# Two conditional residual linear layers merged into one matrix per batch

A Trainium2 kernel in raw Bass, and a series of changes to it. Each change is traced through the code, then its result is given.

For each of eight batches the kernel builds the layer matrices W0 (mixed experts times a mask) and W1 (base plus low-rank product) with their residual identities, multiplies them into one matrix M, and applies M and a combined bias to x. The operands of the low-rank, merge and apply products are split into a high and a low f32r part, so each such product is three groups of TensorE matmuls accumulated in PSUM; the expert mixing and one bias product use fp32 directly. TensorE runs the products; VectorE and ScalarE evacuate the banks and add the biases; they and GpSimd form the splits, and GpSimd and VectorE add the identities. The sync queue carries most loads and all stores, and the ScalarE queue carries the other two loads. Slots in `W1`, `W0_hi`, `M_hi`, `x_hi` and `out_sb` are reused cyclically, and the PSUM tensors `ps_out`, `ps_merge` and `ps_lora` serve several stages; counting semaphores raised by the producing instructions order all of it.

## The reference

~~~python
import numpy as np
import jax
import jax.numpy as jnp
def _softmax(x, axis=-1):
    return jax.nn.softmax(x, axis=axis)
def _gelu(x):
    return jax.nn.gelu(x, approximate=True)
def _silu(x):
    return jax.nn.silu(x)
def _sigmoid(x):
    return jax.nn.sigmoid(x)
def _layernorm(x, axis=-1, eps=1e-05):
    m = jnp.mean(x, axis=axis, keepdims=True)
    v = jnp.var(x, axis=axis, keepdims=True)
    return (x - m) / jnp.sqrt(v + eps)
def _scatter_add(tgt, idx, src, axis=0):
    return tgt.at[idx].add(src)
def _segment_sum(src, seg, n):
    return jax.ops.segment_sum(src, seg, n)
kernel_name = 'mk_cond_resid_d2_seqx_r4_ebd33e'
def setup_inputs(seed: int=0):
    np.random.seed(seed)
    _w = jnp.asarray
    def _rec_inputs():
        import jax
        import jax.numpy as jnp
        _rk = jax.random.key(seed)
        x = 7.22e-05 + 1 * jax.random.normal(jax.random.fold_in(_rk, 1), (8, 512, 256), jnp.float32)
        _lenS = 512 - jax.random.randint(jax.random.fold_in(_rk, 7), (8,), 0, max(1, 512 // 4) + 1, jnp.int32)
        _lenS2 = 512 - jax.random.randint(jax.random.fold_in(_rk, 8), (8,), 0, max(1, 512 // 4) + 1, jnp.int32)
        cond_8 = jax.random.uniform(jax.random.fold_in(_rk, 11), (8, 8), jnp.float32, 0.0, 0.999837)
        return (x, cond_8)
    x, cond_8 = _rec_inputs()
    def _L0_cond_setup():
        import jax, jax.numpy as jnp
        import numpy as np
        key = jax.random.key(seed)
        k1, k2, k3, k4, k5 = jax.random.split(key, 5)
        B, N, T, O, G = (32, 64, 256, 256, 8)
        x = jax.random.normal(k1, (B, N, T), dtype=jnp.float32)
        y = jax.random.uniform(k2, (B, G), dtype=jnp.float32)
        weight = jax.random.normal(k3, (G, O, T), dtype=jnp.float32) * (1.0 / np.sqrt(T))
        mask = jax.random.uniform(k4, (O, T), dtype=jnp.float32)
        bias = jax.random.normal(k5, (O,), dtype=jnp.float32)
        return {'x': x, 'y': y, 'weight': weight, 'mask': mask, 'bias': bias}
    _L0_cond_all = _L0_cond_setup()
    _L0_cond_in = {k: v for k, v in _L0_cond_all.items() if k in ('weight', 'mask', 'bias')}
    del _L0_cond_all
    def _L1_cond_setup():
        import jax, jax.numpy as jnp
        import numpy as np
        R = 16
        ALPHA = 32.0
        SCALING = ALPHA / R
        key = jax.random.key(seed)
        ks = jax.random.split(key, 6)
        B, T, C, O, E = (16, 375, 256, 256, 8)
        x = jax.random.normal(ks[0], (B, T, C), dtype=jnp.float32)
        w = jax.random.uniform(ks[1], (B, E), dtype=jnp.float32)
        W_base = jax.random.normal(ks[2], (O, C), dtype=jnp.float32) * 0.02
        b_base = jax.random.normal(ks[3], (O,), dtype=jnp.float32) * 0.02
        As = jax.random.normal(ks[4], (E, R, C), dtype=jnp.float32) * 0.02
        Bs = jax.random.normal(ks[5], (E, O, R), dtype=jnp.float32) * 0.02
        return {'x': x, 'w': w, 'W_base': W_base, 'b_base': b_base, 'As': As, 'Bs': Bs}
    _L1_cond_all = _L1_cond_setup()
    _L1_cond_in = {k: v for k, v in _L1_cond_all.items() if k in ('W_base', 'b_base', 'As', 'Bs')}
    del _L1_cond_all
    return {'x': x, 'cond_8': cond_8, 'L0_cond_weight': _L0_cond_in['weight'], 'L0_cond_mask': _L0_cond_in['mask'], 'L0_cond_bias': _L0_cond_in['bias'], 'L1_cond_W_base': _L1_cond_in['W_base'], 'L1_cond_b_base': _L1_cond_in['b_base'], 'L1_cond_As': _L1_cond_in['As'], 'L1_cond_Bs': _L1_cond_in['Bs']}
def reference(x, cond_8, L0_cond_weight, L0_cond_mask, L0_cond_bias, L1_cond_W_base, L1_cond_b_base, L1_cond_As, L1_cond_Bs):
    import jax
    import jax.numpy as jnp
    def _L0_cond_ref(x, y, weight, mask, bias):
        import jax, jax.numpy as jnp
        import numpy as np
        masked_w = weight * mask[None, :, :]
        w_bot = jnp.einsum('bg,got->bot', y, masked_w)
        return jnp.einsum('bnt,bot->bno', x, w_bot) + bias
    def _L1_cond_ref(x, w, W_base, b_base, As, Bs):
        import jax, jax.numpy as jnp
        import numpy as np
        R = 16
        ALPHA = 32.0
        SCALING = ALPHA / R
        out = jnp.einsum('btc,oc->bto', x, W_base) + b_base
        h = jnp.einsum('btc,erc->bter', x, As)
        lora = jnp.einsum('bter,eor,be->bto', h, Bs, w)
        return out + lora * SCALING
    x = x + _L0_cond_ref(x, cond_8, L0_cond_weight, L0_cond_mask, L0_cond_bias)
    x = x + _L1_cond_ref(x, cond_8, L1_cond_W_base, L1_cond_b_base, L1_cond_As, L1_cond_Bs)
    return x
_drawn_inputs = setup_inputs
def setup_inputs(seed=0):
    import zlib
    import numpy as np
    out = dict(_drawn_inputs(seed))
    spreads = {}
    factors = {'L1_cond_b_base': 5.545}
    for name, (base, spread) in spreads.items():
        noise = np.random.default_rng([zlib.crc32(name.encode()), seed]).standard_normal(out[name].shape)
        drawn = base * np.exp(spread * noise) if base else spread * noise
        out[name] = jnp.asarray(drawn.astype(out[name].dtype))
    for name, factor in factors.items():
        out[name] = (out[name] * factor).astype(out[name].dtype)
    return out
~~~

## The kernel

This version passes the check below.

~~~python
import concourse.bass as bass
from concourse import mybir
from contextlib import ExitStack
def conditional_residual_kernel(nc: bass.Bass, head: bass.AP, rest: bass.AP, packs: bass.AP, factors_A: bass.AP,
                                factors_B: bass.AP,
                                base: bass.AP, rows: bass.AP, xT: bass.AP, outT: bass.AP):
    f32 = mybir.dt.float32
    f32r = mybir.dt.float32r
    bf16 = mybir.dt.bfloat16
    ALU = mybir.AluOpType
    ACT = mybir.ActivationFunctionType
    P = 128
    NB, _, XW = xT.shape
    NT = 2
    TOK = XW // NT
    C = base.shape[1] // NT
    H = P
    NG = 8
    TB = P // NG
    KQ = 2
    TQ = KQ * TB
    NQ = C // TQ
    MIXW = P
    EXPW = KQ * C
    PACKW = EXPW + NT * TQ
    SCALING = 32.0 / 16
    SINGLE = 4
    XBUF = 4
    W1BUF = 4
    WARM = 28
    assert packs.shape == (NQ - 1, P, PACKW)
    OB0, OB1, OA, OBT = NB, NB + NT, NB + 2 * NT, NB + 2 * NT + C
    cut = MIXW + C
    with ExitStack() as ctx:
        def sb(name, shape, dt=f32):
            return ctx.enter_context(nc.sbuf_tensor(name, shape, dt))
        def pb(name, shape):
            return ctx.enter_context(nc.psum_tensor(name, shape, f32))
        def sem(name):
            return ctx.enter_context(nc.semaphore(name))
        packs_sb = sb("packs_sb", [P, MIXW + NQ * PACKW])
        mix = packs_sb[:, 0:MIXW]
        def pack(q):
            at = MIXW + q * PACKW
            return (packs_sb[:, at:at + EXPW].rearrange("p (k c) -> p k c", k=KQ),
                    packs_sb[:, at + EXPW:at + PACKW].rearrange("p (j t) -> p j t", j=NT))
        lora_sb = sb("lora_sb", [P, OBT + C])
        cond_er = lora_sb[:, 0:NB]
        bias0 = lora_sb[:, OB0:OB0 + NT]
        bias1 = lora_sb[:, OB1:OB1 + NT]
        A_er = lora_sb[:, OA:OA + C]
        B_er = lora_sb[:, OBT:OBT + C]
        base_sb = sb("base_sb", [P, NT, C])
        rows_sb = sb("rows_sb", [P, NT + 1, C])
        base_rows = rows_sb[:, 0:NT, :]
        bias0_row = rows_sb[:, NT, :]
        x_sb = sb("x_sb", [P, NB, NT, TOK])
        warm = sb("warm", [P, 128], bf16)
        table_sb = sb("table_sb", [P, 1])
        ident = sb("ident", [P, P])
        row_products = sb("row_products", [P, C])
        A_bias0 = sb("A_bias0", [P, 1])
        bias_sum = sb("bias_sum", [P, NT])
        base_bias0 = sb("base_bias0", [P, NT])
        low_bias = sb("low_bias", [P, NB])
        bias_sb = sb("bias_sb", [P, NT, NB])
        A_hi = sb("A_hi", [P, C], f32r)
        A_lo = sb("A_lo", [P, C], f32r)
        B_hi = sb("B_hi", [P, NB, C], f32r)
        B_lo = sb("B_lo", [P, NB, C], f32r)
        W1 = sb("W1", [P, W1BUF, NT, C])
        W1_hi = sb("W1_hi", [P, W1BUF, NT, C], f32r)
        W1_lo = sb("W1_lo", [P, W1BUF, NT, C], f32r)
        W0 = sb("W0", [P, NB, NT, C])
        W0_hi = sb("W0_hi", [P, 2, NT, C], f32r)
        W0_lo = sb("W0_lo", [P, 2, NT, C], f32r)
        M_hi = sb("M_hi", [P, 2, NT, C], f32r)
        M_lo = sb("M_lo", [P, 2, NT, C], f32r)
        def diagonal(b):
            return W0[:, b].rearrange("p j (k c) -> p (j k) c", k=NT)[:, 0:2 * NT:NT + 1, :]
        x_hi = sb("x_hi", [P, XBUF, NT, TOK], f32r)
        x_lo = sb("x_lo", [P, XBUF, NT, TOK], f32r)
        out_sb = sb("out_sb", [P, 2, NT, TOK])
        ps_out = [pb(f"ps_out{i}", [P, TOK]) for i in range(2 * NT)]
        ps_merge = [pb(f"ps_merge{i}", [P, NT, C]) for i in range(2)]
        ps_lora = [pb(f"ps_lora{i}", [P, NT, C]) for i in range(2)]
        ps_mix = ps_out
        ps_first = ps_lora + ps_merge
        ps_last = ps_lora[0][:, 0, :]
        ps_bias = ps_out[3][:, 0:NT * NB].rearrange("p (j b) -> p j b", j=NT)
        ps_row = ps_out[3][:, C:2 * C]
        mix_in, lora_arrived, base_in, rows_in = sem("mix_in"), sem("lora_arrived"), sem("base_in"), sem("rows_in")
        B_arrived = sem("B_arrived")
        pack_in = [sem(f"pack_in{q}") for q in range(NQ)]
        x_in = [sem(f"x_in{b}") for b in range(NB)]
        warm_set, ident_zero, ident_done = sem("warm_set"), sem("ident_zero"), sem("ident_done")
        base_done, dots_done, low_done, fixed_done = sem("base_done"), sem("dots_done"), sem("low_done"), sem("fixed_done")
        row_done, bias_mm, bias_done, bhi_done, blo_done = sem("row_done"), sem("bias_mm"), sem("bias_done"), sem("bhi_done"), sem("blo_done")
        ahi_done, alo_done = sem("ahi_done"), sem("alo_done")
        lora_mm, w1_done, w1hi_done, w1lo_done = sem("lora_mm"), sem("w1_done"), sem("w1hi_done"), sem("w1lo_done")
        mix_mm, w0_done, w0hi_done, w0lo_done = sem("mix_mm"), sem("w0_done"), sem("w0hi_done"), sem("w0lo_done")
        ramp_hi, ramp_first, ramp_lo = sem("ramp_hi"), sem("ramp_first"), sem("ramp_lo")
        eye_first, eye_second, eye_done = sem("eye_first"), sem("eye_second"), sem("eye_done")
        merge_mm, mhi_done, mlo_done = sem("merge_mm"), sem("mhi_done"), sem("mlo_done")
        xhi_done, xlo_done = sem("xhi_done"), sem("xlo_done")
        apply_mm = sem("apply_mm")
        out_done = [sem(f"out_done{j}") for j in range(NT)]
        last_done = sem("last_done")
        stored = [[sem(f"stored{i}{j}") for j in range(NT)] for i in range(2)]
        block = ctx.enter_context(nc.Block())
        @block.sync
        def _(sp):
            sp.dma_start(lora_sb[:, 0:OBT], factors_A).then_inc(lora_arrived, 16)
            sp.dma_start(packs_sb[:, 0:cut], head).then_inc(mix_in, 16)
            sp.dma_start(packs_sb[:, cut:MIXW + PACKW], rest).then_inc(pack_in[0], 16)
            for q in range(1, NQ):
                at = MIXW + q * PACKW
                sp.dma_start(packs_sb[:, at:at + PACKW], packs[q - 1]).then_inc(pack_in[q], 16)
            for b in range(NB):
                sp.dma_start(x_sb[:, b], xT[b].rearrange("p (j n) -> p j n", j=NT)).then_inc(x_in[b], 16)
                if b == 0:
                    sp.dma_start(rows_sb[:, :, :], rows.rearrange("p (j c) -> p j c", j=NT + 1)).then_inc(rows_in, 16)
            for b in range(NB):
                for j in range(NT):
                    if b < NB - 1 or j < NT - 1:
                        sp.wait_ge(out_done[j], b + 1)
                        sp.dma_start(outT[b, j], out_sb[:, b % 2, j, :]).then_inc(stored[b % 2][j], 16)
            sp.wait_ge(last_done, 1)
            sp.dma_start(outT[NB - 1, 1, :, 0:TOK // 2],
                         out_sb[:, 1, 1, 0:TOK // 2]).then_inc(stored[1][1], 16)
            sp.wait_ge(out_done[1], NB)
            sp.dma_start(outT[NB - 1, 1, :, TOK // 2:TOK],
                         out_sb[:, 1, 1, TOK // 2:TOK]).then_inc(stored[1][1], 16)
            for i in range(2):
                for j in range(NT):
                    sp.wait_ge(stored[i][j], 16 * (NB // 2 + (i == 1 and j == 1)))
        @block.gpsimd
        def _(pool):
            pool.memset(ident[:, :], 0.0).then_inc(ident_zero, 1)
            pool.wait_ge(ident_zero, 1)
            pool.affine_select(out=ident[:, :], in_=ident[:, :], compare_op=ALU.not_equal, fill=1.0,
                               base=0, pattern=[[-1, P]], channel_multiplier=1).then_inc(ident_done, 1)
            pool.wait_ge(ident_done, 1)
            pool.wait_ge(base_in, 16)
            for j in range(NT):
                diag = base_sb[:, j, j * P:(j + 1) * P]
                pool.tensor_tensor(diag, diag, ident[:, :], ALU.add).then_inc(base_done, 1)
            def w1_lo(b):
                pool.wait_ge(w1hi_done, b + 1)
                if b >= W1BUF:
                    pool.wait_ge(merge_mm, b - W1BUF + 1)
                pool.tensor_tensor(W1_lo[:, b % W1BUF], W1[:, b % W1BUF], W1_hi[:, b % W1BUF].bitcast(f32),
                                   ALU.subtract).then_inc(w1lo_done, 1)
            def w0_lo(b):
                pool.wait_ge(w0hi_done, b - 1)
                pool.wait_ge(merge_mm, b - 1)
                pool.tensor_tensor(W0_lo[:, b % 2], W0[:, b], W0_hi[:, b % 2].bitcast(f32),
                                   ALU.subtract).then_inc(w0lo_done, 1)
            def eye(b):
                pool.tensor_tensor(diagonal(b), diagonal(b), ident[:, :].unsqueeze(1).to_broadcast([P, NT, P]),
                                   ALU.add).then_inc(eye_done, 1)
            w1_lo(0)
            w1_lo(1)
            w1_lo(2)
            pool.wait_ge(w0_done, NQ // 2)
            pool.tensor_tensor(W0[:, 0:2, 0, 0:H], W0[:, 0:2, 0, 0:H], ident[:, :].unsqueeze(1).to_broadcast([P, 2, P]),
                               ALU.add).then_inc(eye_first, 1)
            pool.wait_ge(ramp_hi, 1)
            pool.tensor_tensor(W0_lo[:, :, :, 0:H], W0[:, 0:2, :, 0:H], W0_hi[:, :, :, 0:H].bitcast(f32),
                               ALU.subtract).then_inc(ramp_first, 1)
            w1_lo(3)
            pool.wait_ge(w0_done, NQ)
            pool.wait_ge(xlo_done, 1)
            eye(2)
            eye(3)
            w0_lo(2)
            eye(4)
            w0_lo(3)
            for b in range(4, NB):
                if b + 1 < NB:
                    eye(b + 1)
                w0_lo(b)
                w1_lo(b)
        @block.scalar
        def _(act):
            def b_hi(b):
                nc.scalar.activation(B_hi[:, b], B_er, ACT.Copy,
                                     scale=cond_er[:, b:b + 1]).then_inc(bhi_done, 1)
            def w1_hi(b):
                act.wait_ge(w1_done, b + 1 if b < SINGLE else b // 2 * 2 + 2)
                if b >= W1BUF:
                    act.wait_ge(merge_mm, b - W1BUF + 1)
                nc.scalar.activation(W1_hi[:, b % W1BUF], W1[:, b % W1BUF], ACT.Copy).then_inc(w1hi_done, 1)
            def w0_hi(b):
                act.wait_ge(eye_done, b - 1)
                act.wait_ge(merge_mm, b - 1)
                nc.scalar.activation(W0_hi[:, b % 2], W0[:, b], ACT.Copy).then_inc(w0hi_done, 1)
            def m_hi(b):
                act.wait_ge(merge_mm, b + 1)
                if b >= 2:
                    act.wait_ge(apply_mm, 2 * (b - 1))
                nc.scalar.activation(M_hi[:, b % 2], ps_merge[b % 2][:, :, :], ACT.Copy).then_inc(mhi_done, 1)
            def split_x_hi(b):
                act.wait_ge(x_in[b], 16)
                if b >= XBUF:
                    act.wait_ge(apply_mm, 2 * (b - XBUF + 1))
                nc.scalar.activation(x_hi[:, b % XBUF], x_sb[:, b], ACT.Copy).then_inc(xhi_done, 1)
            def out0(b):
                act.wait_ge(apply_mm, 2 * b + 1)
                if b == 0:
                    act.wait_ge(bias_done, 1)
                if b >= 2:
                    act.wait_ge(stored[b % 2][0], 16 * (b // 2))
                nc.scalar.activation(out_sb[:, b % 2, 0, :], ps_out[b % 2 * NT][:, :], ACT.Identity,
                                     bias=bias_sb[:, 0, b:b + 1]).then_inc(out_done[0], 1)
            act.dma_start(lora_sb[:, OBT:OBT + C], factors_B).then_inc(B_arrived, 16)
            act.wait_ge(warm_set, 1)
            nc.scalar.activation(table_sb[:, :], warm[:, 0:1], ACT.Copy)
            act.dma_start(base_sb[:, :, :], base.rearrange("p (j o) -> p j o", j=NT)).then_inc(base_in, 16)
            act.wait_ge(B_arrived, 16)
            act.wait_ge(lora_arrived, 16)
            for b in range(NB):
                b_hi(b)
            w1_hi(0)
            w1_hi(1)
            w1_hi(2)
            act.wait_ge(eye_first, 1)
            nc.scalar.activation(W0_hi[:, 0:2, :, 0:H], W0[:, 0:2, :, 0:H], ACT.Copy).then_inc(ramp_hi, 1)
            w1_hi(3)
            split_x_hi(0)
            act.wait_ge(rows_in, 16)
            act.wait_ge(w0_done, NQ)
            nc.scalar.activation(ps_row, bias0_row, ACT.Copy).then_inc(row_done, 1)
            for b in range(2):
                act.wait_ge(eye_second, 1)
                nc.scalar.activation(W0_hi[:, b, :, H:C], W0[:, b, :, H:C], ACT.Copy).then_inc(ramp_hi, 1)
            m_hi(0)
            split_x_hi(1)
            w0_hi(2)
            m_hi(1)
            for b in range(NB):
                if b + 3 < NB:
                    w0_hi(b + 3)
                if b + 2 < NB:
                    split_x_hi(b + 2)
                if 4 <= b + 3 < NB:
                    w1_hi(b + 3)
                if b + 2 < NB:
                    m_hi(b + 2)
                out0(b)
            b = NB - 1
            act.wait_ge(apply_mm, 2 * b + 2)
            act.wait_ge(stored[b % 2][1], 16 * (b // 2))
            nc.scalar.activation(out_sb[:, b % 2, 1, 0:TOK // 2], ps_out[b % 2 * NT + 1][:, 0:TOK // 2], ACT.Identity,
                                 bias=bias_sb[:, 1, b:b + 1]).then_inc(last_done, 1)
        @block.vector
        def _(dve):
            nc.vector.memset(warm[:, :], 0.0).then_inc(warm_set, 1)
            def b_lo(b):
                dve.wait_ge(bhi_done, b + 1)
                nc.vector.scalar_tensor_tensor(out=B_lo[:, b], in0=B_er, scalar=cond_er[:, b:b + 1],
                                               in1=B_hi[:, b].bitcast(f32),
                                               op0=ALU.mult, op1=ALU.subtract).then_inc(blo_done, 1)
            def w1(b):
                dve.wait_ge(lora_mm, b + 1)
                nc.vector.tensor_tensor(W1[:, b], ps_first[b][:, :, :], base_sb[:, :, :],
                                        ALU.add).then_inc(w1_done, 1)
            def w1_pair(b):
                dve.wait_ge(w1lo_done, b - W1BUF + 2)
                at = b % W1BUF
                for j in range(NT):
                    dve.wait_ge(lora_mm, b + j + 1)
                    nc.vector.tensor_tensor(W1[:, at:at + 2, j, :], ps_lora[j][:, :, :],
                                            base_sb[:, j, :].unsqueeze(1).to_broadcast([P, 2, C]),
                                            ALU.add).then_inc(w1_done, 1)
            def w0(q):
                dve.wait_ge(mix_mm, q + 1)
                dve.wait_ge(pack_in[q], 16)
                ts = slice(q * TQ, (q + 1) * TQ)
                nc.vector.tensor_tensor(
                    W0[:, :, :, ts].rearrange("p b j t -> p j b t"),
                    ps_mix[q % 4][:, :].rearrange("p (j b t) -> p j b t", j=NT, t=TQ),
                    pack(q)[1].unsqueeze(2).to_broadcast([P, NT, NB, TQ]),
                    ALU.mult).then_inc(w0_done, 1)
            def split_x_lo(b):
                dve.wait_ge(xhi_done, b + 1)
                if b >= XBUF:
                    dve.wait_ge(apply_mm, 2 * (b - XBUF + 1))
                nc.vector.tensor_tensor(x_lo[:, b % XBUF], x_sb[:, b], x_hi[:, b % XBUF].bitcast(f32),
                                        ALU.subtract).then_inc(xlo_done, 1)
            def m_lo(b):
                dve.wait_ge(mhi_done, b + 1)
                if b >= 2:
                    dve.wait_ge(apply_mm, 2 * (b - 1))
                nc.vector.tensor_tensor(M_lo[:, b % 2], ps_merge[b % 2][:, :, :], M_hi[:, b % 2].bitcast(f32),
                                        ALU.subtract).then_inc(mlo_done, 1)
            def out1(b):
                dve.wait_ge(apply_mm, 2 * b + 2)
                if b >= 2:
                    dve.wait_ge(stored[b % 2][1], 16 * (b // 2))
                nc.vector.tensor_scalar(out_sb[:, b % 2, 1, :], ps_out[b % 2 * NT + 1][:, :],
                                        bias_sb[:, 1, b:b + 1], None, ALU.add).then_inc(out_done[1], 1)
            def dot(row, out):
                return nc.vector.tensor_tensor_reduce(out=row_products[:, :], in0=row, in1=ps_row, scale=1.0,
                                                      scalar=0.0, op0=ALU.mult, op1=ALU.add, accum_out=out)
            def ramp_low(b):
                dve.wait_ge(ramp_hi, b + 2)
                nc.vector.tensor_tensor(W0_lo[:, b, :, H:C], W0[:, b, :, H:C], W0_hi[:, b, :, H:C].bitcast(f32),
                                        ALU.subtract).then_inc(ramp_lo, 1)
            dve.wait_ge(lora_arrived, 16)
            nc.vector.tensor_scalar(A_hi[:, :], A_er, SCALING, None, ALU.mult).then_inc(ahi_done, 1)
            dve.wait_ge(ahi_done, 1)
            nc.vector.scalar_tensor_tensor(out=A_lo[:, :], in0=A_er, scalar=SCALING, in1=A_hi[:, :].bitcast(f32),
                                           op0=ALU.mult, op1=ALU.subtract).then_inc(alo_done, 1)
            dve.wait_ge(B_arrived, 16)
            for b in range(4):
                b_lo(b)
            dve.wait_ge(base_done, NT)
            w1(0)
            b_lo(4)
            b_lo(5)
            w1(1)
            w0(0)
            w1(2)
            w0(1)
            w0(2)
            w0(3)
            w1(3)
            w0(4)
            w0(5)
            w0(6)
            w0(7)
            dve.wait_ge(w0_done, NQ)
            nc.vector.tensor_tensor(W0[:, 0:2, 1, H:C], W0[:, 0:2, 1, H:C], ident[:, :].unsqueeze(1).to_broadcast([P, 2, P]),
                                    ALU.add).then_inc(eye_second, 1)
            b_lo(6)
            ramp_low(0)
            ramp_low(1)
            split_x_lo(0)
            b_lo(7)
            m_lo(0)
            dve.wait_ge(row_done, 1)
            dve.wait_ge(rows_in, 16)
            dot(A_er, A_bias0[:, :]).then_inc(dots_done, 1)
            dve.wait_ge(dots_done, 1)
            nc.vector.tensor_scalar(low_bias[:, :], cond_er, A_bias0[:, :], SCALING,
                                    ALU.mult, ALU.mult).then_inc(low_done, 1)
            nc.vector.tensor_tensor(bias_sum[:, :], bias0, bias1, ALU.add).then_inc(fixed_done, 1)
            m_lo(1)
            split_x_lo(1)
            dve.wait_ge(bias_mm, 1)
            for j in range(NT):
                dve.wait_ge(dots_done, 1 + j)
                dot(base_rows[:, j, :], base_bias0[:, j:j + 1]).then_inc(dots_done, 1)
            dve.wait_ge(dots_done, 1 + NT)
            dve.wait_ge(fixed_done, 1)
            for j in range(NT):
                last = nc.vector.tensor_scalar(bias_sb[:, j, :], ps_bias[:, j, :], base_bias0[:, j:j + 1],
                                               bias_sum[:, j:j + 1], ALU.add, ALU.add)
            last.then_inc(bias_done, 1)
            dve.wait_ge(bias_done, 1)
            for b in range(1, NB):
                out1(b - 1)
                if b + 1 < NB:
                    split_x_lo(b + 1)
                    m_lo(b + 1)
                if b == 1 or b == 3:
                    w1_pair(b + 3)
            b = NB - 1
            dve.wait_ge(apply_mm, 2 * b + 3)
            dve.wait_ge(stored[b % 2][1], 16 * (b // 2))
            nc.vector.tensor_scalar(out_sb[:, b % 2, 1, TOK // 2:TOK], ps_last,
                                    bias_sb[:, 1, b:b + 1], None, ALU.add).then_inc(out_done[1], 1)
        @block.tensor
        def _(pe):
            def product(out, terms, lo_ready=None, mid_ready=None):
                for n, (hi_l, _, hi_r, _) in enumerate(terms):
                    nc.tensor.matmul(out, hi_l, hi_r, start=(n == 0), stop=False)
                if mid_ready is not None:
                    pe.wait_ge(*mid_ready)
                for hi_l, _, _, lo_r in terms:
                    nc.tensor.matmul(out, hi_l, lo_r, start=False, stop=False)
                if lo_ready is not None:
                    pe.wait_ge(*lo_ready)
                for n, (_, lo_l, hi_r, _) in enumerate(terms):
                    mm = nc.tensor.matmul(out, lo_l, hi_r, start=False, stop=(n == len(terms) - 1))
                return mm
            def lora_first():
                def term(b, j, left, right, first=False, last=False):
                    return nc.tensor.matmul(ps_lora[b][:, j, :], left[:, j * P:(j + 1) * P], right[:, b],
                                            start=first, stop=last)
                pe.wait_ge(ahi_done, 1)
                pe.wait_ge(bhi_done, 1)
                term(0, 0, A_hi, B_hi, first=True)
                pe.wait_ge(alo_done, 1)
                term(0, 0, A_lo, B_hi)
                pe.wait_ge(bhi_done, 2)
                term(1, 0, A_hi, B_hi, first=True)
                term(1, 0, A_lo, B_hi)
                pe.wait_ge(blo_done, 1)
                term(0, 0, A_hi, B_lo, last=True)
                term(0, 1, A_hi, B_hi, first=True)
                term(0, 1, A_lo, B_hi)
                term(0, 1, A_hi, B_lo, last=True).then_inc(lora_mm, 1)
                pe.wait_ge(blo_done, 2)
                term(1, 0, A_hi, B_lo, last=True)
                term(1, 1, A_hi, B_hi, first=True)
                term(1, 1, A_lo, B_hi)
                term(1, 1, A_hi, B_lo, last=True).then_inc(lora_mm, 1)
            def lora(b):
                pe.wait_ge(blo_done, b + 1)
                for j in range(NT):
                    cols = slice(j * P, (j + 1) * P)
                    mm = product(ps_first[b][:, j, :],
                                 [(A_hi[:, cols], A_lo[:, cols], B_hi[:, b], B_lo[:, b])])
                mm.then_inc(lora_mm, 1)
            def lora_pair(b, j):
                pe.wait_ge(blo_done, b + 2)
                pe.wait_ge(w1_done, b)
                both = slice(b, b + 2)
                cols = slice(j * P, (j + 1) * P)
                product(ps_lora[j][:, :, :],
                        [(A_hi[:, cols], A_lo[:, cols], B_hi[:, both], B_lo[:, both])]).then_inc(lora_mm, 1)
            def mixed(q):
                if q == 0:
                    pe.wait_ge(mix_in, 16)
                else:
                    pe.wait_ge(pack_in[q], 16)
                if q >= 4:
                    pe.wait_ge(w0_done, q - 3)
                dst = ps_mix[q % 4][:, :].rearrange("p (j b k t) -> p j b k t", j=NT, k=KQ, t=TB)
                for k in range(KQ):
                    if q == 0 and k == 1:
                        pe.wait_ge(pack_in[0], 16)
                    for j in range(NT):
                        mm = nc.tensor.matmul(dst[:, j, :, k, :], pack(q)[0][:, k, j * P:(j + 1) * P], mix,
                                              start=True, stop=True)
                mm.then_inc(mix_mm, 1)
            def merge_half(b, i, lo_ready):
                rows = slice(i * P, (i + 1) * P)
                return product(ps_merge[b % 2][:, i, :],
                               [(W0_hi[:, b % 2, j, rows], W0_lo[:, b % 2, j, rows],
                                 W1_hi[:, b % W1BUF, j], W1_lo[:, b % W1BUF, j]) for j in range(NT)], lo_ready)
            def merge(b):
                pe.wait_ge(w0hi_done, b - 1)
                pe.wait_ge(w1lo_done, b + 1)
                pe.wait_ge(mlo_done, b - 1)
                for i in range(NT):
                    mm = merge_half(b, i, (w0lo_done, b - 1))
                mm.then_inc(merge_mm, 1)
            def apply(b):
                pe.wait_ge(mhi_done, b + 1)
                pe.wait_ge(xhi_done, b + 1)
                m_lo_ready = (mlo_done, b + 1)
                for i in range(NT):
                    if b >= 2:
                        pe.wait_ge(out_done[i], b - 1)
                    if b == 1 and i == 1:
                        pe.wait_ge(bias_done, 1)
                    cols = slice(i * P, (i + 1) * P)
                    whole = b < NB - 1 or i < NT - 1
                    for n in [slice(0, TOK)] if whole else [slice(0, TOK // 2), slice(TOK // 2, TOK)]:
                        bank = ps_out[b % 2 * NT + i][:, n] if n.start == 0 else ps_last
                        product(bank, [(M_hi[:, b % 2, j, cols], M_lo[:, b % 2, j, cols],
                                        x_hi[:, b % XBUF, j, n], x_lo[:, b % XBUF, j, n]) for j in range(NT)],
                                m_lo_ready if i == 0 else None,
                                (xlo_done, b + 1) if i == 0 else None).then_inc(apply_mm, 1)
            pe.wait_ge(warm_set, 1)
            for _ in range(WARM):
                nc.tensor.matmul(ps_merge[0][:, 0, 0:P], warm[:, :], warm[:, :], start=True, stop=True)
            lora_first()
            lora(2)
            lora(3)
            for q in range(NQ):
                mixed(q)
            for b in range(2):
                pe.wait_ge(ramp_hi, 1)
                pe.wait_ge(w1lo_done, b + 1)
                pe.wait_ge(w1_done, b + 3)
                merge_half(b, 0, (ramp_first, 1))
            lora_pair(4, 0)
            for b in range(2):
                pe.wait_ge(ramp_hi, 2 + b)
                merge_half(b, 1, (ramp_lo, 1 + b)).then_inc(merge_mm, 1)
            lora_pair(4, 1)
            pe.wait_ge(w0_done, NQ)
            apply(0)
            pe.wait_ge(low_done, 1)
            for i in range(NT):
                mm = nc.tensor.matmul(ps_bias[:, i, :], B_er[:, i * P:(i + 1) * P], low_bias[:, :],
                                      start=True, stop=True)
            mm.then_inc(bias_mm, 1)
            for b in range(1, NB):
                if b + 1 < NB:
                    merge(b + 1)
                apply(b)
                if b == 2:
                    for j in range(NT):
                        lora_pair(6, j)
def kernel(x, cond_8, L0_cond_weight, L0_cond_mask, L0_cond_bias,
           L1_cond_W_base, L1_cond_b_base, L1_cond_As, L1_cond_Bs):
    import numpy as np
    import concourse.bacc as bacc
    from concourse.bass_utils import run_bass_kernel_spmd
    P = 128
    x, cond, weight, mask, bias0, base, bias1, As, Bs = (
        np.asarray(a) for a in (x, cond_8, L0_cond_weight, L0_cond_mask, L0_cond_bias,
                                L1_cond_W_base, L1_cond_b_base, L1_cond_As, L1_cond_Bs))
    NB, TOK, C = x.shape
    G = weight.shape[0]
    NT = C // P
    TB = P // G
    R = As.shape[1]
    def halves(a):
        return np.ascontiguousarray(a.reshape(NT, P, -1).transpose(1, 0, 2).reshape(P, -1))
    KQ = 2
    TQ = KQ * TB
    NQ = C // TQ
    mix = np.zeros((G, TB, NB, TB), cond.dtype)
    for t in range(TB):
        mix[:, t, :, t] = cond.T
    experts = weight.reshape(G, C, NQ, KQ, TB).transpose(0, 4, 2, 3, 1).reshape(P, NQ, KQ * C)
    masks = mask.reshape(NT, P, NQ, TQ).transpose(1, 2, 0, 3).reshape(P, NQ, NT * TQ)
    packs = np.concatenate([mix.reshape(P, P), np.concatenate([experts, masks], axis=2).reshape(P, -1)], axis=1)
    A_er = As.reshape(G * R, C)
    lora = np.concatenate([np.repeat(cond.T, R, axis=0), halves(bias0[:, None]), halves(bias1[:, None]),
                           A_er, Bs.transpose(0, 2, 1).reshape(G * R, C)], axis=1)
    rows = np.concatenate([halves(base), np.broadcast_to(bias0, (P, C))], axis=1)
    xT = np.ascontiguousarray(x.transpose(0, 2, 1).reshape(NB, NT, P, TOK).transpose(0, 2, 1, 3).reshape(NB, P, NT * TOK))
    cut = P + C
    first = P + packs.shape[1] // NQ - P // NQ
    arrays = {"head": packs[:, :cut], "rest": packs[:, cut:first],
              "packs": packs[:, first:].reshape(P, NQ - 1, -1).transpose(1, 0, 2),
              "factors_A": lora[:, :-C], "factors_B": lora[:, -C:], "base": halves(base.T), "rows": rows, "xT": xT}
    arrays = {n: np.ascontiguousarray(a) for n, a in arrays.items()}
    nc = bacc.Bacc("TRN2", target_bir_lowering=False, num_devices=1)
    f32 = mybir.dt.float32
    args = [nc.dram_tensor(f"{n}_dram", a.shape, f32, kind="ExternalInput").ap() for n, a in arrays.items()]
    outT = nc.dram_tensor("outT_dram", (NB, NT, P, TOK), f32, kind="ExternalOutput").ap()
    conditional_residual_kernel(nc, *args, outT)
    r = run_bass_kernel_spmd(nc, [{f"{n}_dram": a for n, a in arrays.items()}], core_ids=[0])
    got = np.asarray(r.results[0]["outT_dram"])
    return np.ascontiguousarray(got.reshape(NB, C, TOK).transpose(0, 2, 1))
~~~

## The check

Each version is built for the chip and then run in the instruction-level simulator with its race detector on. The run must end, and the outputs must be finite and agree with the reference within bounds. A version can fail by a data race (a PSUM bank conflict among them), a semaphore race, a deadlock, NaN or inf, wrong values, a read of memory that it has not written, or a refusal by the build. The simulator fills memory that was never written with NaN and refuses most reads of bytes that still belong to an earlier tile.

## Change 1, to the kernel above

~~~diff
--- before.py
+++ after.py
@@ -24,7 +24,7 @@
     EXPW = KQ * C
     PACKW = EXPW + NT * TQ
     SCALING = 32.0 / 16
-    SINGLE = 4
+    SINGLE = 2
     XBUF = 4
     W1BUF = 4
     WARM = 28
@@ -85,7 +85,7 @@
         ps_merge = [pb(f"ps_merge{i}", [P, NT, C]) for i in range(2)]
         ps_lora = [pb(f"ps_lora{i}", [P, NT, C]) for i in range(2)]
         ps_mix = ps_out
-        ps_first = ps_lora + ps_merge
+        ps_pair = {2: ps_merge, 4: ps_lora, 6: ps_lora}
         ps_last = ps_lora[0][:, 0, :]
         ps_bias = ps_out[3][:, 0:NT * NB].rearrange("p (j b) -> p j b", j=NT)
         ps_row = ps_out[3][:, C:2 * C]
@@ -263,14 +263,15 @@
                                                op0=ALU.mult, op1=ALU.subtract).then_inc(blo_done, 1)
             def w1(b):
                 dve.wait_ge(lora_mm, b + 1)
-                nc.vector.tensor_tensor(W1[:, b], ps_first[b][:, :, :], base_sb[:, :, :],
+                nc.vector.tensor_tensor(W1[:, b], ps_lora[b][:, :, :], base_sb[:, :, :],
                                         ALU.add).then_inc(w1_done, 1)
             def w1_pair(b):
-                dve.wait_ge(w1lo_done, b - W1BUF + 2)
+                if b >= W1BUF:
+                    dve.wait_ge(w1lo_done, b - W1BUF + 2)
                 at = b % W1BUF
                 for j in range(NT):
                     dve.wait_ge(lora_mm, b + j + 1)
-                    nc.vector.tensor_tensor(W1[:, at:at + 2, j, :], ps_lora[j][:, :, :],
+                    nc.vector.tensor_tensor(W1[:, at:at + 2, j, :], ps_pair[b][j][:, :, :],
                                             base_sb[:, j, :].unsqueeze(1).to_broadcast([P, 2, C]),
                                             ALU.add).then_inc(w1_done, 1)
             def w0(q):
@@ -320,12 +321,11 @@
             b_lo(4)
             b_lo(5)
             w1(1)
+            w1_pair(2)
             w0(0)
-            w1(2)
             w0(1)
             w0(2)
             w0(3)
-            w1(3)
             w0(4)
             w0(5)
             w0(6)
@@ -407,19 +407,13 @@
                 term(1, 1, A_hi, B_hi, first=True)
                 term(1, 1, A_lo, B_hi)
                 term(1, 1, A_hi, B_lo, last=True).then_inc(lora_mm, 1)
-            def lora(b):
-                pe.wait_ge(blo_done, b + 1)
-                for j in range(NT):
-                    cols = slice(j * P, (j + 1) * P)
-                    mm = product(ps_first[b][:, j, :],
-                                 [(A_hi[:, cols], A_lo[:, cols], B_hi[:, b], B_lo[:, b])])
-                mm.then_inc(lora_mm, 1)
             def lora_pair(b, j):
                 pe.wait_ge(blo_done, b + 2)
-                pe.wait_ge(w1_done, b)
+                if b >= W1BUF:
+                    pe.wait_ge(w1_done, b)
                 both = slice(b, b + 2)
                 cols = slice(j * P, (j + 1) * P)
-                product(ps_lora[j][:, :, :],
+                product(ps_pair[b][j][:, :, :],
                         [(A_hi[:, cols], A_lo[:, cols], B_hi[:, both], B_lo[:, both])]).then_inc(lora_mm, 1)
             def mixed(q):
                 if q == 0:
@@ -469,8 +463,8 @@
             for _ in range(WARM):
                 nc.tensor.matmul(ps_merge[0][:, 0, 0:P], warm[:, :], warm[:, :], start=True, stop=True)
             lora_first()
-            lora(2)
-            lora(3)
+            for j in range(NT):
+                lora_pair(2, j)
             for q in range(NQ):
                 mixed(q)
             for b in range(2):
~~~

The change computes the low-rank products of batches 2 and 3 as one pair in the ps_merge banks, lowers SINGLE to 2 and runs w1_pair(2) before w0(0). Two things are to be checked: whether w1_pair(2) has read each ps_merge bank before merge_half writes it, and whether w1_hi(2) and w1_hi(3) start only after both halves of their W1 slots are written.

`lora_pair(2, j)` writes `ps_pair[b][j]`, which is `ps_merge[j]`. `lora_first` raises `lora_mm` to 2, so the pair raises it to 3 and 4, the counts `b + j + 1` for which `w1_pair(2)` waits. On DVE `w1(0)` and `w1(1)` raise `w1_done` to 1 and 2, and the two halves of the pair raise it to 3 and 4. The PSUM page of the Trainium skill calls the VectorE queue strict FIFO, so count 3 includes the read of `ps_merge[0]` and count 4 that of `ps_merge[1]`. PE passes `pe.wait_ge(w1_done, b + 3)`, 3 and then 4, before `merge_half(b, 0, ...)` writes bank b. Each bank is read first.

With `SINGLE = 2`, `w1_hi(2)` and `w1_hi(3)` take `b // 2 * 2 + 2`, which is 4 for both. Both halves of slots 2 and 3 are written by then.

The earlier place of `w1_pair(2)` closes no circle. `lora_pair(2, j)` needs only `blo_done` at 4, from the `b_lo` calls ahead of `w1(0)`, and skips its `w1_done` wait because 2 is below `W1BUF`.

Verdict: it passes the check.

Result: the version passed the check.

## Change 2, on top of change 1

~~~diff
--- before.py
+++ after.py
@@ -321,8 +321,8 @@
             b_lo(4)
             b_lo(5)
             w1(1)
+            w0(0)
             w1_pair(2)
-            w0(0)
             w0(1)
             w0(2)
             w0(3)
@@ -410,7 +410,7 @@
             def lora_pair(b, j):
                 pe.wait_ge(blo_done, b + 2)
                 if b >= W1BUF:
-                    pe.wait_ge(w1_done, b)
+                    pe.wait_ge(w1_done, b - 2)
                 both = slice(b, b + 2)
                 cols = slice(j * P, (j + 1) * P)
                 product(ps_pair[b][j][:, :, :],
~~~

The change issues w0(0) ahead of w1_pair(2) and lowers the w1_done count for which lora_pair(4, j) and lora_pair(6, j) wait by two. Two things are to be checked: whether w0(0) can complete without anything that w1_pair(2) has yet to produce, and whether every earlier read of ps_lora is finished before each lora_pair overwrites those banks.

`w0(0)` waits for `mix_mm` at 1 and `pack_in[0]`. On PE `mixed(0)` follows `lora_pair(2, 0)` and `lora_pair(2, 1)`, which need only `blo_done` at 4, raised before `w1(0)`. It writes a `ps_out` bank. Nothing here depends on `w1_pair(2)`, so the reorder is harmless.

`ps_lora[0]` and `ps_lora[1]` are first read by `w1(0)` and `w1(1)`, at `w1_done` 1 and 2; `lora_pair(4, j)` waits for 2, which covers both. `w1_pair(2)` adds counts 3 and 4 from `ps_merge`. `w1_pair(4)` then reads `ps_lora[0]` and `ps_lora[1]` at counts 5 and 6. `lora_pair(6, 0)` waits for `b - 2`, or 4, a count reached before `w1_pair(4)` begins.

PE's other waits do not reach it either. `apply(2)`, just ahead, needs `mlo_done` at 3 from `m_lo(2)`, which DVE issues immediately before `w1_pair(4)`. So PE may write `ps_lora[0]` while DVE is still reading batches 4 and 5 from it. The PSUM page of the Trainium skill forbids two engines on one bank and quadrant at once.

Verdict: it fails with a data race.

Result: the version failed with a data race.

~~~text
PsumBankConflict: PSUM bank conflict (core 0): PE WRITE(ps_lora0) and the earlier DVE READ(ps_lora0) both use PSUM bank 6, partitions 0-31, and nothing orders them: the earlier instruction is DVE instruction #44 and engine PE is only synchronized with DVE instructions through #43. Two engines may not access one 2048-byte PSUM bank within the same 32-partition quadrant at the same time, reads included and whether or not their bytes overlap (here partitions 0-127 on DVE and 0-127 on PE): the bank is one single-ported RAM per partition and the hardware does not arbitrate. On trn2 the NEFF runs to completion and NRT reports TRAINIUM_NC_ERROR_TYPE_PSUM_COLLISION (NRT_EXEC_COMPLETED_WITH_ERR, code 1004), a colliding read can return corrupted data and a colliding Activation or DVE write is mostly dropped; measured for every pairing of a PE write, an Activation read or write and a DVE read or write in one block, clean across quadrants and across banks. Order the two with a semaphore wait, or put them on different banks. (neuron-cc's scheduler fences such pairs, in a pass concourse does not run; Tile serializes the accesses to each PSUM bank.)
[cut]
~~~

## Change 3, on top of change 1

~~~diff
--- before.py
+++ after.py
@@ -24,7 +24,7 @@
     EXPW = KQ * C
     PACKW = EXPW + NT * TQ
     SCALING = 32.0 / 16
-    SINGLE = 2
+    SINGLE = 4
     XBUF = 4
     W1BUF = 4
     WARM = 28
~~~

The change raises SINGLE from 2 to 4, which alters the w1_done count that w1_hi awaits for batch 2. Two things are to be checked: whether w1_hi(2) reads W1 only after w1_pair(2) has written both j halves of that slot, and whether w1_hi(3) does the same for its slot.

`w1_hi` waits for `b + 1 if b < SINGLE else b // 2 * 2 + 2`. With `SINGLE = 4`, batch 2 takes the first form and waits for `w1_done` at 3. On DVE `w1(0)` and `w1(1)` raise the count to 1 and 2. `w1_pair(2)` raises it to 3 after its j = 0 instruction, which fills `W1[:, 2:4, 0, :]`, and to 4 after j = 1, which fills `W1[:, 2:4, 1, :]`. The ScalarE instruction in `w1_hi(2)` reads `W1[:, b % W1BUF]`, both halves of slot 2. At count 3 the j = 1 half may be unwritten, since DVE may still be waiting for `lora_mm` at 4 or be in the middle of that write. ScalarE has passed no other wait that covers it: its earlier waits are for `warm_set`, `B_arrived`, `lora_arrived` and `w1_done` at 1 and 2.

`w1_hi(3)` waits for `w1_done` at 4, which includes both halves of slots 2 and 3, so its own read is ordered.

The unordered access is ScalarE's read of half 1 of `W1` slot 2 against the second write of `w1_pair(2)`.

Verdict: it fails with a data race.

Result: the version failed with a data race.

~~~text
RaceCondition: Single-core race (core 0)
READ(W1) without proper synchronization with prior op WRITE(W1) which is DVE instruction #13, but this READ is only synchronized with DVE instructions through #12.
Prior Instruction I-329 : DVE TensorTensor wait:S[lora_mm]>=4 out=[dt.float32@W1_set+1280:[[2048, 128], [512, 2], [1, 256]]] in=[dt.float32@ps_merge1_set:[[512, 128], [1, 512]], dt.float32@base_sb_set+256:[[512, 128], [0, 2], [1, 256]]] op=AluOpType.add  update:S[w1_done]++1
Current Instruction I-191 : ACT Activation wait:S[w1_done]>=3 out=[dt.float32r@W1_hi_set+1024:[[2048, 128], [1, 512]]] in=[dt.float32@W1_set+1024:[[2048, 128], [1, 512]], 0, 1, 0] func=ActivationFunctionType.Copy  update:S[w1hi_done]++1
~~~

## Change 4, to the kernel above

~~~diff
--- before.py
+++ after.py
@@ -266,10 +266,10 @@
                 nc.vector.tensor_tensor(W1[:, b], ps_first[b][:, :, :], base_sb[:, :, :],
                                         ALU.add).then_inc(w1_done, 1)
             def w1_pair(b):
+                dve.wait_ge(lora_mm, SINGLE + (b - SINGLE) // 2 + 1)
                 dve.wait_ge(w1lo_done, b - W1BUF + 2)
                 at = b % W1BUF
                 for j in range(NT):
-                    dve.wait_ge(lora_mm, b + j + 1)
                     nc.vector.tensor_tensor(W1[:, at:at + 2, j, :], ps_lora[j][:, :, :],
                                             base_sb[:, j, :].unsqueeze(1).to_broadcast([P, 2, C]),
                                             ALU.add).then_inc(w1_done, 1)
~~~

The change replaces the two per-half lora_mm waits in w1_pair with one wait ahead of the loop, at a count derived from SINGLE. Two things are to be checked: whether both lora_pair(4, j) products are complete in ps_lora before w1_pair(4) reads them, and whether both lora_pair(6, j) products are complete before w1_pair(6) reads them.

`lora_first`, `lora(2)` and `lora(3)` raise `lora_mm` to 4; `lora_pair(4, 0)` and `lora_pair(4, 1)` raise it to 5 and 6. The new wait for b = 4 is `4 + 0 + 1`, only 5. DVE, however, issues `w1_pair(4)` after `out1(0)`, which waits for `apply_mm` at 2. That count comes from the last matmul of `apply(0)`, placed after `lora_pair(4, 1)` on PE. The PSUM page of the Trainium skill states that matmuls start and complete in program order, so both products are in `ps_lora` by then.

`lora_pair(6, 0)` and `lora_pair(6, 1)` raise `lora_mm` to 7 and 8, and the new wait for b = 6 is `4 + 1 + 1`, only 6. `w1_pair(6)` runs in the b = 3 trip, after `m_lo(4)`, which waits for `mhi_done` at 5. `m_hi(4)` waits for `merge_mm` at 5, raised by the final matmul of `merge(4)`. PE issues `merge(4)` in its own b = 3 trip, behind both `lora_pair(6, j)` of the b = 2 trip. Matmul order again makes both products complete before the read.

Verdict: it passes the check.

Result: the version passed the check.

## Change 5, on top of change 1

~~~diff
--- before.py
+++ after.py
@@ -24,7 +24,7 @@
     EXPW = KQ * C
     PACKW = EXPW + NT * TQ
     SCALING = 32.0 / 16
-    SINGLE = 2
+    SINGLE = 4
     XBUF = 4
     W1BUF = 4
     WARM = 28
@@ -321,8 +321,8 @@
             b_lo(4)
             b_lo(5)
             w1(1)
+            w0(0)
             w1_pair(2)
-            w0(0)
             w0(1)
             w0(2)
             w0(3)
~~~

The change raises SINGLE from 2 to 4, which alters the w1_done counts in w1_hi, and issues w0(0) ahead of w1_pair(2). Two things are to be checked: whether w0(0) can complete without anything that w1_pair(2) has yet to produce, and whether w1_hi(2) reads W1 only after both j halves of that slot are written.

`w0(0)` needs `mix_mm` at 1 and `pack_in[0]`. PE reaches `mixed(0)` after `lora_pair(2, 0)` and `lora_pair(2, 1)`, which ask only for `blo_done` at 4, supplied by the four `b_lo` calls before `w1(0)`. `w0(0)` reads a `ps_out` bank and counts on `w0_done`. It completes without `w1_pair(2)` and leaves the `w1_done` numbering unchanged.

After `w1(0)` and `w1(1)` that count is 2. `w1_pair(2)` writes `W1[:, 2:4, 0, :]` for count 3 and `W1[:, 2:4, 1, :]` for count 4. With `SINGLE = 4`, the expression `b + 1 if b < SINGLE else b // 2 * 2 + 2` gives `w1_hi(2)` a wait of 3. Its ScalarE copy reads all of `W1[:, 2]`, including the j = 1 half that belongs to count 4. None of ScalarE's earlier waits, on `warm_set`, `B_arrived`, `lora_arrived` and `w1_done` at 1 and 2, covers that half. `w1_hi(3)` waits for 4 and is in order.

So ScalarE can read half 1 of slot 2 before or while DVE writes it; that slot had no earlier contents.

Verdict: it fails with a data race.

Result: the version failed with a data race.

~~~text
RaceCondition: Single-core race (core 0)
READ(W1) without proper synchronization with prior op WRITE(W1) which is DVE instruction #14, but this READ is only synchronized with DVE instructions through #13.
Prior Instruction I-332 : DVE TensorTensor wait:S[lora_mm]>=4 out=[dt.float32@W1_set+1280:[[2048, 128], [512, 2], [1, 256]]] in=[dt.float32@ps_merge1_set:[[512, 128], [1, 512]], dt.float32@base_sb_set+256:[[512, 128], [0, 2], [1, 256]]] op=AluOpType.add  update:S[w1_done]++1
Current Instruction I-191 : ACT Activation wait:S[w1_done]>=3 out=[dt.float32r@W1_hi_set+1024:[[2048, 128], [1, 512]]] in=[dt.float32@W1_set+1024:[[2048, 128], [1, 512]], 0, 1, 0] func=ActivationFunctionType.Copy  update:S[w1hi_done]++1
~~~
